# Halving the tail of the expert block: last combine, final gated sum, residual add and output store of the last chunk in two column halves

A Trainium2 kernel in raw Bass, reviewed for correctness before it was run.

## The reference

~~~python
import numpy as np
import jax
import jax.numpy as jnp
def _softmax(x, axis=-1):
    return jax.nn.softmax(x, axis=axis)
def _gelu(x):
    return jax.nn.gelu(x, approximate=True)
def _silu(x):
    return jax.nn.silu(x)
def _sigmoid(x):
    return jax.nn.sigmoid(x)
def _layernorm(x, axis=-1, eps=1e-05):
    m = jnp.mean(x, axis=axis, keepdims=True)
    v = jnp.var(x, axis=axis, keepdims=True)
    return (x - m) / jnp.sqrt(v + eps)
def _scatter_add(tgt, idx, src, axis=0):
    return tgt.at[idx].add(src)
def _segment_sum(src, seg, n):
    return jax.ops.segment_sum(src, seg, n)
kernel_name = 'mk_adaln_d1_jaxref_r8_123a10'
def setup_inputs(seed: int=0):
    np.random.seed(seed)
    _w = jnp.asarray
    def _L0_attn_setup():
        import jax, jax.numpy as jnp
        import numpy as np
        N_HEAD = 16
        PAGE_SIZE = 32
        ROPE_THETA = 10000.0
        def _rope_tables(T, D, dtype):
            inv = 1.0 / ROPE_THETA ** (np.arange(0, D, 2, dtype=np.float32) / D)
            ang = np.outer(np.arange(T, dtype=np.float32), inv)
            return (jnp.asarray(np.cos(ang), dtype), jnp.asarray(np.sin(ang), dtype))
        def _apply_rope(x, cos, sin):
            x1 = x[..., 0::2]
            x2 = x[..., 1::2]
            c = cos[None, :, None, :]
            s = sin[None, :, None, :]
            out = jnp.stack([x1 * c - x2 * s, x1 * s + x2 * c], axis=-1)
            return out.reshape(x.shape)
        key = jax.random.key(seed)
        ks = jax.random.split(key, 6)
        B, T, E = (2, 256, 128)
        L = E // 2
        sc = lambda fan: 1.0 / np.sqrt(fan)
        return {'x': jax.random.normal(ks[0], (B, T, E), jnp.float32), 'wq': jax.random.normal(ks[1], (E, E), jnp.float32) * sc(E), 'w_down': jax.random.normal(ks[2], (E, L), jnp.float32) * sc(E), 'wk_up': jax.random.normal(ks[3], (L, E), jnp.float32) * sc(L), 'wv_up': jax.random.normal(ks[4], (L, E), jnp.float32) * sc(L), 'wo': jax.random.normal(ks[5], (E, E), jnp.float32) * sc(E)}
    _L0_attn_in = _L0_attn_setup()
    def _L0_ffn_setup():
        import jax, jax.numpy as jnp
        import numpy as np
        B, S, H, F, E, R, TOPK = (4, 256, 128, 512, 4, 4, 2)
        def _more_forward(x, Wg, bg, W1, b1, W2, b2):
            b, s, h = x.shape
            cur = x
            for r in range(R):
                flat = cur.reshape(-1, h)
                logits = flat @ Wg[r] + bg[r]
                vals, idx = jax.lax.top_k(logits, TOPK)
                w = jax.nn.softmax(vals, axis=-1)
                cw = jnp.sum(jax.nn.one_hot(idx, E, dtype=flat.dtype) * w[..., None], axis=1)
                hmid = jax.nn.gelu(jnp.einsum('nh,ehf->enf', flat, W1) + b1[:, None, :])
                y = jnp.einsum('enf,efh->enh', hmid, W2) + b2[:, None, :]
                out = jnp.einsum('ne,enh->nh', cw, y)
                cur = cur + out.reshape(b, s, h)
            return cur
        key = jax.random.key(seed)
        ks = jax.random.split(key, 8)
        scale = 0.02
        return {'x': jax.random.normal(ks[0], (B, S, H), dtype=jnp.float32), 'Wg': jax.random.normal(ks[1], (R, H, E), dtype=jnp.float32) * scale, 'bg': jnp.zeros((R, E), dtype=jnp.float32), 'W1': jax.random.normal(ks[2], (E, H, F), dtype=jnp.float32) * scale, 'b1': jnp.zeros((E, F), dtype=jnp.float32), 'W2': jax.random.normal(ks[3], (E, F, H), dtype=jnp.float32) * scale, 'b2': jnp.zeros((E, H), dtype=jnp.float32)}
    _L0_ffn_in = _L0_ffn_setup()
    _L0_c = _w((lambda *s: np.random.randn(*s).astype(np.float32) * 0.05)(2, 128))
    _L0_wmod = _w((lambda *s: np.random.randn(*s).astype(np.float32) * 0.05)(128, 6 * 128) * 128 ** (-0.5))
    _d = {'L0_attn_x': _L0_attn_in['x'], 'L0_attn_wq': _L0_attn_in['wq'], 'L0_attn_w_down': _L0_attn_in['w_down'], 'L0_attn_wk_up': _L0_attn_in['wk_up'], 'L0_attn_wv_up': _L0_attn_in['wv_up'], 'L0_attn_wo': _L0_attn_in['wo'], 'L0_ffn_Wg': _L0_ffn_in['Wg'], 'L0_ffn_bg': _L0_ffn_in['bg'], 'L0_ffn_W1': _L0_ffn_in['W1'], 'L0_ffn_b1': _L0_ffn_in['b1'], 'L0_ffn_W2': _L0_ffn_in['W2'], 'L0_ffn_b2': _L0_ffn_in['b2'], 'L0_c': _L0_c, 'L0_wmod': _L0_wmod}
    _x0 = _d['L0_attn_x']
    _d['L0_attn_x'] = jax.random.normal(jax.random.fold_in(jax.random.key(seed), 1), (2, 1024, 128), dtype=_x0.dtype)
    del _x0
    return _d
def reference(L0_attn_x, L0_attn_wq, L0_attn_w_down, L0_attn_wk_up, L0_attn_wv_up, L0_attn_wo, L0_ffn_Wg, L0_ffn_bg, L0_ffn_W1, L0_ffn_b1, L0_ffn_W2, L0_ffn_b2, L0_c, L0_wmod):
    def _L0_attn_ref(x, wq, w_down, wk_up, wv_up, wo):
        import jax, jax.numpy as jnp
        import numpy as np
        N_HEAD = 16
        PAGE_SIZE = 32
        ROPE_THETA = 10000.0
        def _rope_tables(T, D, dtype):
            inv = 1.0 / ROPE_THETA ** (np.arange(0, D, 2, dtype=np.float32) / D)
            ang = np.outer(np.arange(T, dtype=np.float32), inv)
            return (jnp.asarray(np.cos(ang), dtype), jnp.asarray(np.sin(ang), dtype))
        def _apply_rope(x, cos, sin):
            x1 = x[..., 0::2]
            x2 = x[..., 1::2]
            c = cos[None, :, None, :]
            s = sin[None, :, None, :]
            out = jnp.stack([x1 * c - x2 * s, x1 * s + x2 * c], axis=-1)
            return out.reshape(x.shape)
        B, T, E = x.shape
        H = N_HEAD
        D = E // H
        q = (x @ wq).reshape(B, T, H, D)
        lat = x @ w_down
        k = (lat @ wk_up).reshape(B, T, H, D)
        v = (lat @ wv_up).reshape(B, T, H, D)
        cos, sin = _rope_tables(T, D, x.dtype)
        q = _apply_rope(q, cos, sin)
        k = _apply_rope(k, cos, sin)
        scale = 1.0 / jnp.sqrt(jnp.asarray(D, x.dtype))
        scores = jnp.einsum('bqhd,bkhd->bhqk', q, k) * scale
        pages = jnp.arange(T) // PAGE_SIZE
        allowed = pages[None, :] <= pages[:, None]
        scores = jnp.where(allowed[None, None], scores, jnp.finfo(scores.dtype).min)
        attn = jax.nn.softmax(scores, axis=-1)
        out = jnp.einsum('bhqk,bkhd->bqhd', attn, v).reshape(B, T, E)
        return out @ wo
    def _L0_ffn_ref(x, Wg, bg, W1, b1, W2, b2):
        import jax, jax.numpy as jnp
        import numpy as np
        B, S, H, F, E, R, TOPK = (4, 256, 128, 512, 4, 4, 2)
        def _more_forward(x, Wg, bg, W1, b1, W2, b2):
            b, s, h = x.shape
            cur = x
            for r in range(R):
                flat = cur.reshape(-1, h)
                logits = flat @ Wg[r] + bg[r]
                vals, idx = jax.lax.top_k(logits, TOPK)
                w = jax.nn.softmax(vals, axis=-1)
                cw = jnp.sum(jax.nn.one_hot(idx, E, dtype=flat.dtype) * w[..., None], axis=1)
                hmid = jax.nn.gelu(jnp.einsum('nh,ehf->enf', flat, W1) + b1[:, None, :])
                y = jnp.einsum('enf,efh->enh', hmid, W2) + b2[:, None, :]
                out = jnp.einsum('ne,enh->nh', cw, y)
                cur = cur + out.reshape(b, s, h)
            return cur
        return _more_forward(x, Wg, bg, W1, b1, W2, b2)
    x = L0_attn_x
    mod = (_silu(L0_c) @ L0_wmod).reshape(L0_c.shape[0], 6, 1, -1)
    sa, ca, ga, sb, cb, gb = (mod[:, 0], mod[:, 1], mod[:, 2], mod[:, 3], mod[:, 4], mod[:, 5])
    ga = (2 * (ga >= 0) - 1) * jnp.maximum(jnp.abs(ga), 0.25)
    gb = (2 * (gb >= 0) - 1) * jnp.maximum(jnp.abs(gb), 0.25)
    h = _layernorm(x, axis=-1) * (1 + ca) + sa
    x = x + ga * _L0_attn_ref(h, L0_attn_wq, L0_attn_w_down, L0_attn_wk_up, L0_attn_wv_up, L0_attn_wo)
    h = _layernorm(x, axis=-1) * (1 + cb) + sb
    x = x + gb * _L0_ffn_ref(h, L0_ffn_Wg, L0_ffn_bg, L0_ffn_W1, L0_ffn_b1, L0_ffn_W2, L0_ffn_b2)
    return x
_drawn_inputs = setup_inputs
def setup_inputs(seed=0):
    import zlib
    import numpy as np
    out = dict(_drawn_inputs(seed))
    spreads = {'L0_ffn_bg': (0.0, 0.484), 'L0_ffn_b1': (0.0, 0.625), 'L0_ffn_b2': (0.0, 0.1)}
    factors = {}
    for name, (base, spread) in spreads.items():
        noise = np.random.default_rng([zlib.crc32(name.encode()), seed]).standard_normal(out[name].shape)
        drawn = base * np.exp(spread * noise) if base else spread * noise
        out[name] = jnp.asarray(drawn.astype(out[name].dtype))
    for name, factor in factors.items():
        out[name] = (out[name] * factor).astype(out[name].dtype)
    return out
~~~

## The kernel before

This version passed the check below.

Parts that the change does not touch are left out, as marked.

~~~python
import concourse.bass as bass
import numpy as np
from concourse import mybir
from contextlib import ExitStack
F32 = mybir.dt.float32
F32R = mybir.dt.float32r
BF16 = mybir.dt.bfloat16
I32 = mybir.dt.int32
ALU = mybir.AluOpType
ACT = mybir.ActivationFunctionType
AX = mybir.AxisListType
P = 128
B, T, E = 2, 1024, 128
NH, D = 16, 8
LAT = 64
NE, R, FF = 4, 4, 512
PAGE = 32
TOK = B * T
NT = TOK // P
CH = 512
NCH = TOK // CH
TPC = CH // P
JB = T // P
TPB = T // CH
HG = 4
NG = NH // HG
GROUPS = B * NG
SLOTS = 3
SCALE = float(D) ** -0.5
EPS = 1e-5
ROOT_GUESS = 1597463007
ROOT_STEPS = 3
Q_PIECE = [0, 0, 1]
K_PIECE = [0, 1, 0]
TERMS = len(Q_PIECE)
HROWS = 32
ROW_MAX = TERMS * D
ROW_PAGE = ROW_MAX + 2
ROW_END = ROW_PAGE + 4
NPAGE = T // PAGE
PPB = P // PAGE
MASKED = -3.0e38
UNITS = [
# ... lines 44 to 54 left out
NU = len(UNITS)
FIRST_UNIT = [0, 3]
LAST_UNIT = [2, NU - 1]
BINS = [
# ... lines 59 to 69 left out
PAIRS = HG // 2
NBINS = len(BINS) * PAIRS
LEAD = 4
TURN_AFTER = 2 * PAIRS
PARTS = 3
PAIR_HEADS = [2, 0]
BUSY, BUSY_LAST = 256, 3
BUSY_PREP, BUSY_START, BUSY_TURN = 5, 1, 1
BUSY_SHORT, BUSY_FULL = 2, 2
# ... lines 79 to 85 left out
SCORE_PIECES = [cut(ROW_PAGE, ROW_END, [(j, off, q0, nq, P if j // TPC == c else 0, True) for j, off, q0, nq in blocks])
                for c, blocks in UNITS]
BIN_PIECES = [cut(ROW_MAX, ROW_END, [(t, x * keys, k0, keys, P if k0 + keys == (t + 1) * P else 0, False)
                                     for x, (t, k0) in enumerate(blocks)])
              for blocks, keys, _, _ in BINS]
MOST_PIECES = max(len(p) for p in SCORE_PIECES + BIN_PIECES)
class Mem:
    def __init__(self, nc, stack):
        self.nc, self.stack = nc, stack
    def sb(self, name, shape, dt=F32):
        return self.stack.enter_context(self.nc.sbuf_tensor(name, shape, dt))
    def ps(self, name, shape, dt=F32):
        return self.stack.enter_context(self.nc.psum_tensor(name, shape, dt))
    def sem(self, name):
        return self.stack.enter_context(self.nc.semaphore(name))
def adaln_block(nc, w, out):
    with ExitStack() as stack:
        m = Mem(nc, stack)
        m.w, m.out = w, out
        m.qp = nc.dram_tensor("q_rows", (GROUPS, HG, HROWS, T), F32).ap()
        m.kp = nc.dram_tensor("k_rows", (GROUPS, HG, HROWS, T), F32).ap()
# ... lines 107 to 127 left out
        with ExitStack() as upto_attention:
# ... lines 129 to 145 left out
            m.cur_hi, m.cur_lo = m.pieces[0][:, :, 0, :], m.pieces[0][:, :, 1, :]
            m.cwb = [m.pieces[1][:, 2 * s:2 * s + 2, :, :].bitcast(F32).rearrange("p c x n -> p (c x) n") for s in range(2)]
            with ExitStack() as part:
                attention(nc, m, Mem(nc, part))
            with ExitStack() as part:
                ffn(nc, m, Mem(nc, part))
def root_guess(nc, link, m, tiles):
    ve, rstd, nw = m.ve[:, tiles, :], m.rstd[:, tiles, :], m.nw[:, tiles, :]
    link(nc.vector.tensor_scalar(ve, m.mv[:, tiles, 1:2], EPS, None, ALU.add))
    link(nc.vector.tensor_scalar(nw.bitcast(I32), ve.bitcast(I32), 1, None, ALU.arith_shift_right))
    return nc.vector.tensor_scalar(rstd.bitcast(I32), nw.bitcast(I32), -1, ROOT_GUESS, ALU.mult, ALU.add)
def root_refine(eng, link, m, tiles):
    ve, rstd, nw = m.ve[:, tiles, :], m.rstd[:, tiles, :], m.nw[:, tiles, :]
    for _ in range(ROOT_STEPS):
        link(eng.tensor_tensor(nw, rstd, rstd, ALU.mult))
        link(eng.tensor_tensor(nw, nw, ve, ALU.mult))
        link(eng.tensor_scalar(nw, nw, -0.5, 1.5, ALU.mult, ALU.add))
        link(eng.tensor_tensor(rstd, rstd, nw, ALU.mult))
def chunk_tiles(c):
    return slice(TPC * c, TPC * (c + 1))
def scaled(eng, m, dst, t):
    return eng.tensor_scalar(dst[:, t, :], m.x[:, t, :], m.mv[:, t, 0:1], m.rstd[:, t, :], ALU.subtract, ALU.mult)
def load_group(sp, m, g, s):
    for dst, src in ((m.ks[s], m.kp), (m.qs[s], m.qp)):
# ... lines 170 to 177 left out
def prep(nc, m, l):
# ... lines 179 to 206 left out
    with nc.Block() as block:
# ... lines 208 to 274 left out
        def _(v):
# ... lines 276 to 296 left out
            def rotate(c):
                tab = slice(CH * (c % 2), CH * (c % 2) + CH)
                for side, (ready, pp) in enumerate(((q_ok, pq), (k_ok, pk))):
                    n = 2 * c + side
                    v.wait_ge(ready, c + 1)
                    nc.vector.tensor_tensor(rc[side][:, :], pp[0][:, :], cos[:, tab], ALU.mult)
                    s = nc.vector.tensor_tensor(rs[side][:, :], pp[1][:, :], sin[:, tab], ALU.mult)
                    s.then_inc(rot_read, 1)
                    v.wait_ge(rot_read, n + 1)
                    if c >= 2:
                        v.wait_ge(piece0, n - 3)
                        v.wait_ge(piece1, n - 3)
                    nc.vector.tensor_tensor(ro[side][:, c % 2, :], rc[side][:, :], rs[side][:, :], ALU.add).then_inc(rot, 1)
            v.wait_ge(exp_c, 1)
            link(nc.vector.tensor_scalar(ce[:, :], ce[:, :], 1.0, None, ALU.add))
            link(nc.vector.reciprocal(ce[:, :], ce[:, :]))
            nc.vector.tensor_tensor(sc[:, :], ct[:, :], ce[:, :], ALU.mult).then_inc(silu_c, 1)
            moments([0])
            normed(0)
            v.wait_ge(mods, 1)
            link(nc.vector.tensor_copy(m.modc[:, :, :], pmod[:, 0:6 * B].rearrange("p (i b) -> p i b", b=B)))
            for i in (1, 4):
                s = nc.vector.tensor_scalar(m.modc[:, i, :], m.modc[:, i, :], 1.0, None, ALU.add)
            s.then_inc(mod_read, 1)
            v.wait_ge(in_w, 64)
            for dst, src in ((wqs, wq), (wks, wk)):
                pd, ps = (a[:, :].rearrange("p (i two) -> p i two", two=2) for a in (dst, src))
                nc.vector.tensor_scalar(pd[:, :, 0:1], ps[:, :, 1:2], -1.0, None, ALU.mult)
                s = nc.vector.tensor_copy(pd[:, :, 1:2], ps[:, :, 0:1])
            s.then_inc(swap_ok, 1)
# ... lines 327 to 338 left out
        def _(pe):
# ... lines 340 to 343 left out
            for b in range(B):
                mm = nc.tensor.matmul(pmod[:, E + b * E:E + (b + 1) * E], sc[:, b:b + 1].broadcast_to([P, P]),
                                      wmod[:, 2 * E:3 * E], start=True, stop=True)
            mm.then_inc(mods, 1)
            def turn(c):
                pe.wait_ge(xn_ok, c + 1)
                if c >= 2:
                    pe.wait_ge(h_ok, c - 1)
                for i in range(TPC):
                    mm = nc.tensor.transpose(turned[c % 2][:, i * P:(i + 1) * P], xn[:, TPC * c + i, :], m.ident[:, :])
                mm.then_inc(turn_ok, 1)
            turn(0)
            pe.wait_ge(swap_ok, 1)
            for c in range(NCH):
# ... lines 358 to 374 left out
                for i in range(TPC):
                    mm = nc.tensor.matmul(pmod[:, i * P:(i + 1) * P], lat[:, c % 2, i * P:(i + 1) * P], wv[:, :],
                                          start=True, stop=True)
                mm.then_inc(v_ok, 1)
                if c == 0:
                    turn(1)
            for _ in range(BUSY_PREP):
                nc.tensor.matmul(turned[0][:, :], m.ident[:, :], m.cur[:, 0, :], start=True, stop=True)
def attention(nc, m, l):
    ST_RING, PROBS, MX_RING = 3, 3, 2
# ... lines 385 to 407 left out
    CHAIN = 3
    STEPS = GROUPS * NU
    MAXIMA = NBINS * GROUPS + GROUPS
    FIRST_TILE = STEPS - NU - LEAD + 2
    heads, turned, added = [mx[:, i, 0, :] for i in range(2)], mx[:, 0, 1, 0:P], mx[:, 1, 1, 0:E]
    TILES = 3 * TPC
    NORM_STEP = 10
# ... lines 415 to 418 left out
    def bin_at(g, n):
        return n if g == 0 else NBINS + (NBINS + 1) * (g - 1) + n + (n >= TURN_AFTER)
    def turn_at(g):
        return NBINS + (NBINS + 1) * g + (TURN_AFTER if g + 1 < GROUPS else 0)
    def turn_due(m_unit):
        g, u = divmod(m_unit, NU)
        return g - 1 if 1 <= g <= GROUPS and u == TURN_AFTER // PAIRS - 1 else None
    with nc.Block() as block:
        @block.sync
        def _(sp):
# ... lines 429 to 444 left out
            sp.dma_start(m.b1[:, :, :], m.w["b1"]).then_inc(small_in, 16)
            sp.dma_start(m.b2[:, :], m.w["b2"]).then_inc(small_in, 16)
            sp.dma_start(m.tri[:, :, :, :], m.w["tri"]).then_inc(small_in, 16)
            sp.wait_ge(m.pieces_out, 16 * NCH * 2 * TERMS)
# ... lines 449 to 539 left out
        def _(v):
# ... lines 541 to 575 left out
            def bounded(g, t, s):
                link(nc.vector.tensor_scalar(t, g, -1.0, None, ALU.mult))
                link(nc.vector.tensor_tensor(t, t, g, ALU.max))
                link(nc.vector.tensor_scalar(t, t, 0.25, None, ALU.max))
                link(nc.vector.tensor_scalar(s, g, 0.0, 2.0, ALU.is_ge, ALU.mult))
                link(nc.vector.tensor_scalar(s, s, -1.0, None, ALU.add))
                link(nc.vector.tensor_tensor(t, t, s, ALU.mult))
            def divide(t):
                v.wait_ge(heads_ok, t + 1)
# ... lines 585 to 589 left out
                nc.vector.tensor_tensor(att[:, t % 2, :, :], o[:, :, 0:D],
                                        rec[:, t % 2, :, :].broadcast_to([P, NH, D]), ALU.mult).then_inc(att_ok, 1)
            def keep_turned(t):
                v.wait_ge(back_ok, t + 1)
# ... lines 594 to 596 left out
            def residual(t):
                v.wait_ge(add_ok, t + 1)
                nc.vector.tensor_tensor(m.x[:, t, :], m.x[:, t, :], added, ALU.add).then_inc(x_ok, 1)
                v.wait_ge(x_ok, t + 1)
                nc.vector.bn_stats(m.stats[:, t, :], m.x[:, t, :]).then_inc(stat_ok, 1)
# ... lines 602 to 608 left out
            for b in range(B):
                nc.vector.tensor_tensor(m.wog[:, b, :], m.wo[:, :], gt[:, b, :], ALU.mult).then_inc(wog_ok, 1)
                nc.vector.tensor_scalar(m.gbd[:, b, :], m.ident[:, :], bt[:, b:b + 1], None, ALU.mult)
            for step in range(TILES + 3):
                if step < TILES:
# ... lines 614 to 623 left out
        def _(pe):
# ... lines 625 to 632 left out
            def score(k, h, x):
                g, u = divmod(k, NU)
                s, n, r0, c = g % SLOTS, HG * k + h, HROWS * h, UNITS[u][0]
                rows, j, off, q, w = SCORE_PIECES[u][x]
                mm = nc.tensor.matmul(st[:, n % ST_RING, off:off + w], m.ks[s][r0:r0 + rows, j * P:(j + 1) * P],
                                      m.qs[s][r0:r0 + rows, c * CH + q:c * CH + q + w], start=True, stop=True)
                if x == len(SCORE_PIECES[u]) - 1:
                    mm.then_inc(st_done, 1)
            def bin_room(g, n):
                at = bin_at(g, n)
# ... lines 643 to 646 left out
            def bin_piece(g, n, x):
# ... lines 648 to 650 left out
                for i in range(2):
                    r0 = HROWS * (PAIR_HEADS[pair] + i)
                    mm = nc.tensor.matmul(mx[:, at % MX_RING, i, off:off + w], m.qs[s][r0:r0 + rows, t * P:(t + 1) * P],
                                          m.ks[s][r0:r0 + rows, k0:k0 + w], start=True, stop=True)
                if x == len(BIN_PIECES[b]) - 1:
                    mm.then_inc(bin_full, 1)
            def fill_bin(g, n):
                bin_room(g, n)
                for x in range(len(BIN_PIECES[n // PAIRS])):
                    bin_piece(g, n, x)
            def keep_busy(k, slot):
                keys = m.ks[k // NU % SLOTS]
                for i in range(BUSY_SHORT if k < NU or k % NU in LAST_UNIT else BUSY_FULL):
                    nc.tensor.matmul(mx[:, slot, i, :], keys[:, 0:P], keys[:, 0:CH], start=True, stop=True)
            def keep_busy_late(k):
# ... lines 666 to 687 left out
            def weigh(k):
# ... lines 689 to 696 left out
                for j, off, q0, nq in blocks:
                    for h in range(HG):
                        mm = nc.tensor.matmul(ov[32 * h:32 * h + 32, q0:q0 + nq],
                                              vs[s][:, j, h, :], probs[k % PROBS][:, h, off:off + nq],
                                              start=u in FIRST_UNIT, stop=u in LAST_UNIT,
                                              skip_group_check=True)
                mm.then_inc(pv_done, 1)
            def turn_maxima(g):
                at = turn_at(g)
# ... lines 706 to 710 left out
            def to_tokens(t):
# ... lines 712 to 717 left out
                for hg in range(NG):
                    mm = nc.tensor.transpose(heads[heads_use(t) % 2][:, hg * P:(hg + 1) * P],
                                             m.ovs[:, b * NG + hg, c, i * P:(i + 1) * P], m.ident[:, :])
                mm.then_inc(heads_ok, 1)
            def back(t):
                pe.wait_ge(att_ok, t + 1)
# ... lines 724 to 734 left out
            def normed():
                pe.wait_ge(xn_ok, TPC)
                pe.wait_ge(att_ok, NORM_STEP)
                for i in range(TPC):
                    mm = nc.tensor.transpose(heads[(NORM_STEP + 1) % 2][:, i * P:(i + 1) * P], xn[:, i, :], m.ident[:, :])
                mm.then_inc(ht_ok, 1)
            def project(step):
                if 0 <= step < TILES:
# ... lines 743 to 759 left out
            for k in range(STEPS):
# ... lines 761 to 763 left out
                if k >= 1:
                    weigh(k - 1)
                else:
                    for _ in range(BUSY_FULL):
                        nc.tensor.matmul(ov[:, :], m.ks[0][:, 0:P], m.ks[0][:, 0:CH], start=True, stop=True)
# ... lines 769 to 775 left out
def ffn(nc, m, l):
    Q = FF // P
    K = NE * Q
    CHUNKS = R * NCH
    N = CHUNKS * K
    AHEAD, RING = 3, 4
    m.gates = nc.dram_tensor("gate_rows", (2, NE * TPC, P), F32).ap()
    cur_hi, cur_lo, cwb = m.cur_hi, m.cur_lo, m.cwb
    gel = [l.sb(f"gel{i}", [P, CH]) for i in range(RING)]
    gel_hi = [l.sb(f"gel_hi{i}", [P, CH], F32R) for i in range(RING)]
    gel_lo = [l.sb(f"gel_lo{i}", [P, CH], F32R) for i in range(RING)]
    part = l.sb("part", [P, 2, CH])
    log = l.sb("log", [P, TPC, NE])
    ge, gt = l.sb("at_least", [P, TPC, NE, NE]), l.sb("above", [P, TPC, NE, NE])
# ... lines 790 to 797 left out
    cur_ok, hi_ok, hid_ok, gel_ok, lo_ok, y_ok = (
        l.sem(n) for n in ("cur_ok", "hi_ok", "hid_ok", "gel_ok", "lo_ok", "y_ok"))
    log_ok, gap_ok, th_ok, cw_ok, turn_ok, cwt_ok, part_ok, add_ok, chain = (
        l.sem(n) for n in ("log_ok", "gap_ok", "th_ok", "cw_ok", "pcw_ok", "cwt_ok", "part_ok", "addf_ok", "chain"))
    gate_out = l.sem("gate_out")
    gate_in = [l.sem(f"gate_in{i}") for i in range(2)]
    last_ok, out_ok, stored = (l.sem(n) for n in ("last_ok", "out_ok", "stored"))
    heads_ok, rec_ok, att_ok, back_ok, att_sb, wo_ok, x_ok, stat_ok = (
        l.sem(n) for n in ("headsf_ok", "recf_ok", "attf_ok", "backf_ok", "attf_sb", "wof_ok", "xf_ok", "statf_ok"))
    guess, var_ok, refined, xn_ok, ht_ok, h_ok = (
        l.sem(n) for n in ("guessf", "varf_ok", "refinedf", "xnf_ok", "htf_ok", "hf_ok"))
    LINKS = 10
    def split_step(n):
        return n // K, n % K // Q, n % Q
    FIRST = 3 * TPC
    TO_TOKENS = [6, 8, 12, 17]
    DIVIDE = [7, 9, 13, 18]
    BACK = [8, 14, 18, 22]
    TURNED = [9, 15, 19, 23]
    WO = [10, 16, 20, 24]
    RESIDUAL = [11, 17, 21, 25]
    GUESS = 26
    SCALED = {2: 5, 3: 29}
    LINKS_ROOT = 4 * ROOT_STEPS
    FIRST_COMBINE = 6
    NORMED = {1: 1, 2: 10, 3: 31}
    HIDDEN = {1: 2, 2: 11, 3: 32}
    START = {0: -1, 1: 4, 2: 15, 3: 33, 4: 44}
    RANKS, TANH, WEIGHTS = (1, 3, 4, 5), 6, 7
    LAST = 28
# ... lines 828 to 833 left out
    heads, turned, added = plog, pcw[:, 0:P], pcw[:, P:P + E]
    def last_bank(c):
        return pcw if c % 2 else plog
    with nc.Block() as block:
        @block.tensor
        def _(pe):
# ... lines 840 to 851 left out
            def down(n):
                k, e, q = split_step(n)
                if q == 0 and NE * k + e >= 2:
                    pe.wait_ge(part_ok, NE * k + e - 1)
                pe.wait_ge(lo_ok, n + 1)
                o, x, first, last = y[e % 2][:, :], e * Q + q, q == 0, q == Q - 1
# ... lines 858 to 860 left out
            def logits(k):
# ... lines 862 to 870 left out
                for i in range(TPC):
                    mm = nc.tensor.matmul(plog[:, i * NE:(i + 1) * NE], m.cur[:, c, i * P:(i + 1) * P],
                                          m.wg[:, r, :], start=True, stop=True)
                mm.then_inc(log_ok, 1)
            def turn(k):
                pe.wait_ge(cw_ok, k + 1)
                if k >= 1:
                    pe.wait_ge(cwt_ok, k)
                if k in (1, 2):
                    pe.wait_ge(x_ok, 1 if k == 1 else 4)
                nc.tensor.transpose(pcw[0:NE * TPC, 0:P], cw[:, :, :].rearrange("p e t -> p (e t)"),
                                    m.ident[:, :]).then_inc(turn_ok, 1)
            def normed(c):
                if c == 1:
                    pe.wait_ge(chain, 1)
                else:
                    pe.wait_ge(att_ok, 2 if c == 2 else 4)
                pe.wait_ge(xn_ok, TPC * c)
                for i in range(TPC):
                    mm = nc.tensor.transpose(plog[:, i * P:(i + 1) * P], m.xn[:, TPC * c + i, :], m.ident[:, :])
                mm.then_inc(ht_ok, 1)
            def to_tokens(i):
                if i in (0, 3):
                    pe.wait_ge(chain, LINKS * (1 if i == 0 else 2) + 1)
                elif i == 1:
                    pe.wait_ge(att_ok, 1)
                else:
                    pe.wait_ge(h_ok, 2)
                for hg in range(NG):
                    mm = nc.tensor.transpose(heads[:, hg * P:(hg + 1) * P],
                                             m.ovs[:, NG + hg, 1, i * P:(i + 1) * P], m.ident[:, :])
                mm.then_inc(heads_ok, 1)
            def back(i):
                pe.wait_ge(att_ok, i + 1)
                if i < 2:
                    pe.wait_ge(cwt_ok, i + 1)
                else:
                    pe.wait_ge(x_ok, i)
                nc.tensor.transpose(turned, m.att[:, i % 2, :, :].rearrange("p h d -> p (h d)"),
                                    m.ident[:, :]).then_inc(back_ok, 1)
            def wo(i):
                pe.wait_ge(att_sb, i + 1)
                nc.tensor.matmul(added, m.att_t[:, i % 2, :], m.wog[:, B - 1, :], start=True, stop=True).then_inc(wo_ok, 1)
            def last(c):
                pe.wait_ge(add_ok, NE * (CHUNKS - NCH + c + 1))
                if c == 0:
                    pe.wait_ge(gap_ok, CHUNKS)
                elif c == 1:
                    pe.wait_ge(cwt_ok, CHUNKS)
                else:
                    pe.wait_ge(out_ok, c - 1)
                for i in range(TPC):
                    mm = nc.tensor.matmul(last_bank(c)[:, i * P:(i + 1) * P], m.cur[:, c, i * P:(i + 1) * P],
                                          m.gbd[:, c // 2, :], start=True, stop=True)
                mm.then_inc(last_ok, 1)
            def last_sum():
                c = NCH - 1
                pe.wait_ge(add_ok, NE * CHUNKS - 1)
                pe.wait_ge(out_ok, c - 1)
                for i in range(TPC):
                    nc.tensor.matmul(last_bank(c)[:, i * P:(i + 1) * P], m.cur[:, c, i * P:(i + 1) * P],
                                     m.gbd[:, c // 2, :], start=i == 0, stop=False, skip_group_check=True)
                pe.wait_ge(part_ok, NE * CHUNKS)
                for i in range(TPC):
                    mm = nc.tensor.matmul(last_bank(c)[:, i * P:(i + 1) * P], part[:, (NE - 1) % 2, i * P:(i + 1) * P],
                                          m.gbd[:, c // 2, :], start=False, stop=True, skip_group_check=True)
                mm.then_inc(last_ok, 1)
            def events(n):
                for c, at in NORMED.items():
                    if at == n:
                        normed(c)
                for i in range(TPC):
                    if WO[i] == n:
                        wo(i)
                    if TO_TOKENS[i] == n:
                        to_tokens(i)
                    if BACK[i] == n:
                        back(i)
                for k in range(CHUNKS):
                    if start(k) == n:
                        logits(k)
                    if turn_step(k) == n:
                        turn(k)
                    if k >= CHUNKS - NCH and K * k + LAST == n:
                        last(k - (CHUNKS - NCH))
            for n in range(AHEAD):
                up(n)
                if n == 0:
                    logits(0)
            for n in range(N):
                if n + AHEAD < N:
                    up(n + AHEAD)
                events(n)
                down(n)
            last_sum()
        @block.scalar
        def _(act):
            def gelu(n):
                k, e, q = split_step(n)
                act.wait_ge(hid_ok, n + 1)
                if n >= RING:
                    act.wait_ge(y_ok, n - RING + 1)
                bias = m.b1[:, e, q:q + 1]
                nc.scalar.activation(gel[n % RING][:, :], hid[n % RING][:, :], ACT.Gelu_apprx_tanh, bias=bias)
                nc.scalar.activation(gel_hi[n % RING][:, :], hid[n % RING][:, :], ACT.Gelu_apprx_tanh,
                                     bias=bias).then_inc(gel_ok, 1)
            def tanh(k):
                act.wait_ge(gap_ok, k + 1)
                nc.scalar.activation(th[:, :, :], gap[:, :, :], ACT.Tanh).then_inc(th_ok, 1)
# ... lines 980 to 989 left out
            def events(n):
                for c, at in HIDDEN.items():
                    if at == n:
                        hidden(c)
                for k in range(1, CHUNKS):
                    if start(k) + TANH == n:
                        tanh(k)
                for k in range(CHUNKS):
                    if keep_step(k) == n:
                        keep(k)
# ... lines 1000 to 1006 left out
        def _(v):
# ... lines 1008 to 1015 left out
                    ins.then_inc(chain, 1)
                    v.wait_ge(chain, LINKS * k + at[0])
                return link
            def ranks(k, stage):
                link = linker(k, [0, 3, 5, 7][stage])
                if stage == 0:
                    v.wait_ge(log_ok, k + 1)
                    link(nc.vector.tensor_tensor(log[:, :, :], plog[:, 0:TPC * NE].rearrange("p (t e) -> p t e", e=NE),
                                                 m.bg[:, k // NCH, :, :].broadcast_to([P, TPC, NE]), ALU.add))
                    other = log[:, :, :].rearrange("p t (e j) -> p t e j", e=1).broadcast_to([P, TPC, NE, NE])
                    own = log[:, :, :].rearrange("p t (e j) -> p t e j", j=1).broadcast_to([P, TPC, NE, NE])
                    link(nc.vector.tensor_tensor(ge[:, :, :, :], other, own, ALU.is_ge))
                    link(nc.vector.tensor_tensor(gt[:, :, :, :], other, own, ALU.is_gt))
                if stage == 1:
                    tri = [m.tri[:, i:i + 1, :, :].broadcast_to([P, TPC, NE, NE]) for i in range(2)]
                    nc.vector.tensor_tensor(ge[:, :, :, :], ge[:, :, :, :], tri[0], ALU.mult)
                    link(nc.vector.tensor_tensor(gt[:, :, :, :], gt[:, :, :, :], tri[1], ALU.mult))
                    link(nc.vector.tensor_tensor(ge[:, :, :, :], ge[:, :, :, :], gt[:, :, :, :], ALU.add))
                if stage == 2:
                    link(nc.vector.tensor_reduce(rank[:, :, :], ge[:, :, :, :], AX.X, ALU.add))
                    nc.vector.tensor_scalar(half[:, :, :], rank[:, :, :], 1.5, 0.5, ALU.is_lt, ALU.mult)
                    link(nc.vector.tensor_scalar(hdiff[:, :, :], rank[:, :, :], 0.5, None, ALU.is_lt))
                if stage == 3:
                    link(nc.vector.tensor_tensor(hdiff[:, :, :], hdiff[:, :, :], half[:, :, :], ALU.subtract))
                    link(nc.vector.tensor_tensor(dl[:, :, :], hdiff[:, :, :], log[:, :, :], ALU.mult))
                    nc.vector.tensor_reduce(gap[:, :, :], dl[:, :, :], AX.X, ALU.add).then_inc(gap_ok, 1)
            def weights(k):
                link = linker(k, LINKS - 1)
                v.wait_ge(th_ok, k + 1)
                if k >= 1:
                    v.wait_ge(turn_ok, k)
                by_token = cw[:, :, :].rearrange("p e t -> p t e")
                link(nc.vector.tensor_tensor(by_token, hdiff[:, :, :], th[:, :, :].broadcast_to([P, TPC, NE]),
                                             ALU.mult))
                nc.vector.tensor_tensor(by_token, by_token, half[:, :, :], ALU.add).then_inc(cw_ok, 1)
            def combine(k, e):
                n = NE * k + e
                v.wait_ge(y_ok, Q * (n + 1))
                if e == 0:
                    v.wait_ge(gate_in[k % 2], 16 * (k // 2 + 1))
                if n >= 2:
                    v.wait_ge(add_ok, n - 1)
                nc.vector.scalar_tensor_tensor(out=part[:, e % 2, :], in0=y[e % 2][:, :], scalar=m.b2[:, e:e + 1],
                                               in1=cwb[k % 2][:, e, :], op0=ALU.add, op1=ALU.mult).then_inc(part_ok, 1)
            def result(c):
                v.wait_ge(last_ok, c + 1)
                xs = m.x[:, TPC * c:TPC * (c + 1), :]
                nc.vector.tensor_tensor(xs, xs, last_bank(c)[:, :].rearrange("p (t e) -> p t e", e=E),
                                        ALU.add).then_inc(out_ok, 1)
            def divide(i):
                v.wait_ge(heads_ok, i + 1)
                if i >= 2:
                    v.wait_ge(back_ok, i - 1)
                o = heads[:, :].rearrange("p (h r) -> p h r", r=32)
                nc.vector.reciprocal(m.rec[:, i % 2, :, :], o[:, :, D:D + 1]).then_inc(rec_ok, 1)
                v.wait_ge(rec_ok, i + 1)
                nc.vector.tensor_tensor(m.att[:, i % 2, :, :], o[:, :, 0:D],
                                        m.rec[:, i % 2, :, :].broadcast_to([P, NH, D]), ALU.mult).then_inc(att_ok, 1)
            def keep_turned(i):
                v.wait_ge(back_ok, i + 1)
                if i >= 2:
                    v.wait_ge(wo_ok, i - 1)
                nc.vector.tensor_copy(m.att_t[:, i % 2, :], turned).then_inc(att_sb, 1)
            def residual(i):
                t = FIRST + i
                v.wait_ge(wo_ok, i + 1)
                nc.vector.tensor_tensor(m.x[:, t, :], m.x[:, t, :], added, ALU.add).then_inc(x_ok, 1)
                v.wait_ge(x_ok, i + 1)
                nc.vector.bn_stats(m.stats[:, t, :], m.x[:, t, :]).then_inc(stat_ok, 1)
            def scale(c):
                if c >= 2:
                    v.wait_ge(refined, LINKS_ROOT * (c - 1))
                for t in range(TPC * c, TPC * (c + 1)):
                    scaled(nc.vector, m, m.xn, t).then_inc(xn_ok, 1)
            def root():
                links = [0]
                def link(ins):
                    links[0] += 1
                    ins.then_inc(guess, 1)
                    v.wait_ge(guess, links[0])
                v.wait_ge(stat_ok, TPC)
                for t in range(FIRST, FIRST + TPC):
                    last = nc.vector.bn_aggr(m.mv[:, t, :], m.stats[:, t, :])
                link(last)
                root_guess(nc, link, m, chunk_tiles(NCH - 1)).then_inc(var_ok, 1)
            def events(n):
                for i in range(TPC):
                    if DIVIDE[i] == n:
                        divide(i)
                    if TURNED[i] == n:
                        keep_turned(i)
# ... lines 1107 to 1110 left out
                for c, at in SCALED.items():
                    if at == n:
                        scale(c)
                for k in range(1, CHUNKS):
                    for stage, at in enumerate(RANKS):
                        if start(k) + at == n:
                            ranks(k, stage)
                    if start(k) + WEIGHTS == n:
                        weights(k)
                    if k >= CHUNKS - NCH and K * k + LAST == n - 1:
                        result(k - (CHUNKS - NCH))
            scale(1)
            for stage in range(len(RANKS)):
# ... lines 1124 to 1136 left out
        def _(pool):
# ... lines 1138 to 1152 left out
                nc.gpsimd.tensor_tensor(cur_lo[:, c, :], m.cur[:, c, :], cur_hi[:, c, :],
                                        ALU.subtract).then_inc(cur_ok, 1)
            def accumulate(k, e):
                c, n = k % NCH, NE * k + e
                pool.wait_ge(part_ok, n + 1)
                if n >= 1:
                    pool.wait_ge(add_ok, n)
                nc.gpsimd.tensor_tensor(m.cur[:, c, :], m.cur[:, c, :], part[:, e % 2, :],
                                        ALU.add).then_inc(add_ok, 1)
            norm(2)
            parts(1)
            for k in range(CHUNKS):
                for e in range(NE):
                    if NE * k + e < NE * CHUNKS - 1:
                        accumulate(k, e)
                    if (k, e) == (0, 2):
                        parts(2)
                    if (k, e) == (1, 1):
                        norm(3)
                if k == 1:
                    parts(3)
                    parts(4)
                if 1 <= k and k + NCH < CHUNKS:
                    pool.wait_ge(add_ok, NE * (k + 1))
                    parts(k + NCH)
        @block.sync
        def _(sp):
            def spread(k):
                s = k % 2
                sp.wait_ge(cwt_ok, k + 1)
                if k >= 2:
                    sp.wait_ge(gate_in[s], 16 * (k // 2))
                sp.dma_start(m.gates[s], cwt[:, :]).then_inc(gate_out, 16)
                sp.wait_ge(gate_out, 16 * (k + 1))
                if k >= 2:
                    sp.wait_ge(part_ok, NE * (k - 1))
                sp.dma_start(cwb[s][:, :, :].rearrange("p e n -> p (e n)"),
                             m.gates[s].rearrange("(a r) p -> a (r p)", a=1).broadcast_to([P, NE * CH]))\
                    .then_inc(gate_in[s], 16)
            for k in range(CHUNKS):
                spread(k)
            for c in range(NCH):
                sp.wait_ge(out_ok, c + 1)
                sp.dma_start(m.out.rearrange("b (t p) e -> p (b t) e", p=P)[:, TPC * c:TPC * (c + 1), :],
                             m.x[:, TPC * c:TPC * (c + 1), :]).then_inc(stored, 16)
            sp.wait_ge(stored, 16 * NCH)
def constants():
    inv = 1.0 / 10000.0 ** (np.arange(0, D, 2, dtype=np.float32) / D)
    ang = np.outer(np.arange(T, dtype=np.float32), inv)
    pair = np.arange(P) % D // 2
    page = np.arange(T) // PAGE % PPB
    own = np.arange(PPB)[:, None]
    k_rows = np.zeros((HROWS - ROW_MAX, T), np.float32)
    k_rows[0:2] = 1.0
    k_rows[2:2 + PPB] = page[None, :] == own
    q_rows = np.zeros((HROWS - ROW_MAX, T), np.float32)
    q_rows[2:2 + PPB] = np.where(page[None, :] < own, MASKED, 0.0)
    j, e = np.arange(NE)[None, :], np.arange(NE)[:, None]
    return {
        "cos": np.ascontiguousarray(np.cos(ang).T[pair]),
        "sin": np.ascontiguousarray(np.sin(ang).T[pair]),
        "ident": np.eye(P, dtype=np.float32),
        "k_rows": k_rows,
        "q_rows": q_rows,
        "tri": np.broadcast_to(np.stack([j < e, j > e]).astype(np.float32), (P, 2, NE, NE)).copy(),
    }
_INS = {
    "x": "L0_attn_x", "wq": "L0_attn_wq", "w_down": "L0_attn_w_down", "wk_up": "L0_attn_wk_up",
    "wv_up": "L0_attn_wv_up", "wo": "L0_attn_wo", "Wg": "L0_ffn_Wg", "bg": "L0_ffn_bg", "W1": "L0_ffn_W1",
    "b1": "L0_ffn_b1", "W2": "L0_ffn_W2", "b2": "L0_ffn_b2", "c": "L0_c", "wmod": "L0_wmod",
}
def kernel(**inputs):
    import concourse.bacc as bacc
    from concourse.bass_utils import run_bass_kernel_spmd
    nc = bacc.Bacc("TRN2", target_bir_lowering=False, num_devices=1)
    arrays, dram = {}, {}
    given = {name: np.ascontiguousarray(inputs[full]) for name, full in _INS.items()}
    given["c"] = np.ascontiguousarray(given["c"].T)
    given["Wg"] = np.ascontiguousarray(given["Wg"].transpose(1, 0, 2))
    given["bg"] = np.ascontiguousarray(np.broadcast_to(given["bg"][None, :, None, :], (P, R, 1, NE)))
    given["b1"] = np.ascontiguousarray(given["b1"].reshape(NE, FF // P, P).transpose(2, 0, 1))
    given["b2"] = np.ascontiguousarray(given["b2"].T)
    for name, a in {**given, **constants()}.items():
        arrays[f"in_{name}"] = a
        dram[name] = nc.dram_tensor(f"in_{name}", a.shape, mybir.dt.from_np(a.dtype), kind="ExternalInput").ap()
    out = nc.dram_tensor("out", (B, T, E), F32, kind="ExternalOutput").ap()
    adaln_block(nc, dram, out)
    return run_bass_kernel_spmd(nc, [arrays], core_ids=[0]).results[0]["out"]
~~~

## The change

The end of the kernel is a serial chain: the last combine on VectorE, four gating matmuls, the residual add, then the store. The change cuts this chain into two halves of 256 columns (two token tiles) for the last chunk only. TensorE can then start on the first half of `part` while VectorE computes the second, and the first half's residual add and store can start early. Semaphore targets on `part_ok`, `last_ok`, `out_ok` and `stored` each grow by one step to count the extra half.

~~~diff
--- before.py
+++ after.py
@@ -929,13 +929,15 @@
                 pe.wait_ge(out_ok, c - 1)
                 for i in range(TPC):
                     nc.tensor.matmul(last_bank(c)[:, i * P:(i + 1) * P], m.cur[:, c, i * P:(i + 1) * P],
                                      m.gbd[:, c // 2, :], start=i == 0, stop=False, skip_group_check=True)
-                pe.wait_ge(part_ok, NE * CHUNKS)
                 for i in range(TPC):
+                    if i % 2 == 0:
+                        pe.wait_ge(part_ok, NE * CHUNKS + i // 2)
                     mm = nc.tensor.matmul(last_bank(c)[:, i * P:(i + 1) * P], part[:, (NE - 1) % 2, i * P:(i + 1) * P],
                                           m.gbd[:, c // 2, :], start=False, stop=True, skip_group_check=True)
-                mm.then_inc(last_ok, 1)
+                    if i % 2 == 1:
+                        mm.then_inc(last_ok, 1)
             def events(n):
                 for c, at in NORMED.items():
                     if at == n:
                         normed(c)
@@ -1054,15 +1056,20 @@
                 if e == 0:
                     v.wait_ge(gate_in[k % 2], 16 * (k // 2 + 1))
                 if n >= 2:
                     v.wait_ge(add_ok, n - 1)
-                nc.vector.scalar_tensor_tensor(out=part[:, e % 2, :], in0=y[e % 2][:, :], scalar=m.b2[:, e:e + 1],
-                                               in1=cwb[k % 2][:, e, :], op0=ALU.add, op1=ALU.mult).then_inc(part_ok, 1)
+                W = CH if n + 1 < NE * CHUNKS else CH // 2
+                for x in range(0, CH, W):
+                    nc.vector.scalar_tensor_tensor(out=part[:, e % 2, x:x + W], in0=y[e % 2][:, x:x + W],
+                                                   scalar=m.b2[:, e:e + 1], in1=cwb[k % 2][:, e, x:x + W],
+                                                   op0=ALU.add, op1=ALU.mult).then_inc(part_ok, 1)
             def result(c):
-                v.wait_ge(last_ok, c + 1)
-                xs = m.x[:, TPC * c:TPC * (c + 1), :]
-                nc.vector.tensor_tensor(xs, xs, last_bank(c)[:, :].rearrange("p (t e) -> p t e", e=E),
-                                        ALU.add).then_inc(out_ok, 1)
+                W = TPC if c < NCH - 1 else TPC // 2
+                for x in range(0, TPC, W):
+                    v.wait_ge(last_ok, c + 1 + x // W)
+                    xs = m.x[:, TPC * c + x:TPC * c + x + W, :]
+                    nc.vector.tensor_tensor(xs, xs, last_bank(c)[:, x * P:(x + W) * P].rearrange("p (t e) -> p t e", e=E),
+                                            ALU.add).then_inc(out_ok, 1)
             def divide(i):
                 v.wait_ge(heads_ok, i + 1)
                 if i >= 2:
                     v.wait_ge(back_ok, i - 1)
@@ -1191,12 +1198,15 @@
                     .then_inc(gate_in[s], 16)
             for k in range(CHUNKS):
                 spread(k)
             for c in range(NCH):
-                sp.wait_ge(out_ok, c + 1)
-                sp.dma_start(m.out.rearrange("b (t p) e -> p (b t) e", p=P)[:, TPC * c:TPC * (c + 1), :],
-                             m.x[:, TPC * c:TPC * (c + 1), :]).then_inc(stored, 16)
-            sp.wait_ge(stored, 16 * NCH)
+                W = TPC if c < NCH - 1 else TPC // 2
+                for x in range(0, TPC, W):
+                    t = TPC * c + x
+                    sp.wait_ge(out_ok, c + 1 + x // W)
+                    sp.dma_start(m.out.rearrange("b (t p) e -> p (b t) e", p=P)[:, t:t + W, :],
+                                 m.x[:, t:t + W, :]).then_inc(stored, 16)
+            sp.wait_ge(stored, 16 * (NCH + 1))
 def constants():
     inv = 1.0 / 10000.0 ** (np.arange(0, D, 2, dtype=np.float32) / D)
     ang = np.outer(np.arange(T, dtype=np.float32), inv)
     pair = np.arange(P) % D // 2
~~~

## The check

The check is the build for the chip, then a run in the instruction-level simulator with its race detector on. The run must end, and the outputs must be finite and agree with the reference within bounds. The ways it can end:

A. it passes
B. a data race: two accesses to the same memory (SBUF, PSUM or DRAM) that nothing orders, a PSUM bank conflict among them
C. a semaphore race: a wait that different increments can meet, or an increment or clear that is not ordered with a wait and can change what the wait sees
D. deadlock or hang: instructions wait on each other for ever, whether the build finds the cycle, the simulator stops, or the run times out
E. NaN or inf turns up in an output or on the way
F. wrong values: finite, but they differ from the reference by more than the check allows
G. a read of memory that was never written or still holds another tile's data, or an access out of bounds
H. the build refuses the kernel: no space, an operand or instruction that the hardware rules do not allow, or a check of the builder such as low-precision accumulation
I. the chip stops the program with an error

## The review, before the run

Constants: `NE`=4, `CHUNKS`=16, `NCH`=4, `TPC`=4, `CH`=512, `P`=128, so `NE * CHUNKS` is 64.

**`part_ok`.** Combines n=0..62 give 63 increments. n=63 takes `W`=256 and gives 64, then 65. `last_sum` waits for 64 at i=0 and 65 at i=2. Matmuls i=0,1 read `part` columns 0..255, the first half; i=2,3 read 256..511. The other waits top out at 63 (`accumulate`), 62 (`down`) and 56 (`spread`). VectorE is the only incrementer. Safe.

**`last_ok`.** `last(0..2)` gives 3. `last(3)` would sit at step 16*15+28=268, past N=256, so it never runs. `last_sum` gives 4 after i=1 and 5 after i=3. `result(3)` waits for 4, then 5. Safe as counting.

**`out_ok` and `stored`.** `out_ok` reaches 5, and the store waits are 4 and 5. `last_sum` needs 2, which is `result(1)`, the previous reader of `pcw`. Five stores give 80 = `16 * (NCH + 1)`. Only the full total is awaited, so stores in flight together do no harm.

**SBUF overlap.** VectorE writes `part[:, 1, 256:512]` while TensorE reads columns 0..255: disjoint bytes. The two stores and the two adds use `m.x` tiles 12..13 and 14..15, also disjoint.

**Shapes.** `last_bank(c)[:, x * P:(x + W) * P]` is 256 columns for x=0 and x=2, rearranged to [P,2,128] to match `xs`. The `cwb` and `y` slices are [P,256]. These are fine.

**Accumulation bits.** Only the first matmul has `start=i == 0`. The other tiles find clear bits and overwrite, then the `part` matmuls accumulate. The order is unchanged, and no `start=True` falls between the halves. Values and numerics are as before.

**PSUM bank of the final sum: the least trusted place.** `last_bank(3)` is `pcw`, since 3 % 2 = 1. All four tiles are 128 fp32 columns of that one 2 KiB bank, on all 128 partitions.

The end now runs like this:
- VectorE: combine half 0 (`part_ok` 64), combine half 1 (65), wait `last_ok` >= 4, read `pcw[:, 0:256]`.
- TensorE: wait 64, matmuls i=0,1 (`last_ok` 4), wait 65, matmuls i=2,3 write `pcw[:, 256:512]` (`last_ok` 5).

The first-half residual add waits only for matmul i=1. Matmuls i=2,3 wait only for the second combine half, which precedes that add in VectorE's own stream. No edge goes from the add (`out_ok` 4) to i=2, and none from i=3 to the add. A VectorE read and TensorE writes of the same bank and quadrants are therefore unordered.

The overlap is real in time too. By the time `last_ok` is 4, the second combine half is done or nearly so. TensorE then starts i=2 just as VectorE starts reading.

Disjoint columns do not help. The Trainium skill's PSUM page says two engines in one bank and 32-partition quadrant collide whatever the columns, and that this raises an error and corrupts reads.

The old code avoided this, because its single `last_ok` came after i=3. Elsewhere the kernel guards by bank: `turn(k)` writes `pcw` columns 0..127 yet waits `x_ok` for k in (1, 2), so that `residual` has finished reading `added` in columns 128..255.

A repair would put the second half in another free bank, such as `plog` once `result(2)` is done. Delaying i=2 until `out_ok` 4 would also work but loses some overlap.

The second combine half reads `y[1]`, which TensorE no longer writes, so there is no conflict there.

A pass would need a checker that compares only byte ranges in PSUM.

Chances: A 0.10, B 0.84, C 0.01, D 0.01, E 0.005, F 0.015, G 0.01, H 0.005, I 0.005.

Forecast: B.

## The result

The version failed with a data race.

~~~text
PsumBankConflict: PSUM bank conflict (core 0): DVE READ(pcw) and the earlier PE WRITE(pcw) both use PSUM bank 7, partitions 0-31, and nothing orders them: the earlier instruction is PE instruction #3532 and engine DVE is only synchronized with PE instructions through #3530. Two engines may not access one 2048-byte PSUM bank within the same 32-partition quadrant at the same time, reads included and whether or not their bytes overlap (here partitions 0-127 on PE and 0-127 on DVE): the bank is one single-ported RAM per partition and the hardware does not arbitrate. On trn2 the NEFF runs to completion and NRT reports TRAINIUM_NC_ERROR_TYPE_PSUM_COLLISION (NRT_EXEC_COMPLETED_WITH_ERR, code 1004), a colliding read can return corrupted data and a colliding Activation or DVE write is mostly dropped; measured for every pairing of a PE write, an Activation read or write and a DVE read or write in one block, clean across quadrants and across banks. Order the two with a semaphore wait, or put them on different banks. (neuron-cc's scheduler fences such pairs, in a pass concourse does not run; Tile serializes the accesses to each PSUM bank.)
Prior Instruction I-6729 :  PE Matmult out=[dt.float32@pcw_set+384:[[512, 128], [1, 128]]] in=[dt.float32@gb_diag_set+128:[[256, 128], [1, 128]], dt.float32@part_set+896:[[1024, 128], [1, 128]]] start_tensor_calc=False stop_tensor_calc=True tile_size=(128, 128) tile_position=(0, 0)  update:S[last_ok]++1
Current Instruction I-9065 : DVE TensorTensor wait:S[last_ok]>=4 out=[dt.float32@x_sb_set+1536:[[2048, 128], [1, 256]]] in=[dt.float32@x_sb_set+1536:[[2048, 128], [1, 256]], dt.float32@pcw_set:[[512, 128], [1, 256]]] op=AluOpType.add  update:S[out_ok]++1
~~~

## The repair

A later version passed the same check. Against the failing version:

~~~diff
--- before.py
+++ after.py
@@ -920,26 +920,27 @@
                 else:
                     pe.wait_ge(out_ok, c - 1)
                 for i in range(TPC):
                     mm = nc.tensor.matmul(last_bank(c)[:, i * P:(i + 1) * P], m.cur[:, c, i * P:(i + 1) * P],
                                           m.gbd[:, c // 2, :], start=True, stop=True)
                 mm.then_inc(last_ok, 1)
             def last_sum():
                 c = NCH - 1
                 pe.wait_ge(add_ok, NE * CHUNKS - 1)
-                pe.wait_ge(out_ok, c - 1)
+                pe.wait_ge(out_ok, c)
                 for i in range(TPC):
-                    nc.tensor.matmul(last_bank(c)[:, i * P:(i + 1) * P], m.cur[:, c, i * P:(i + 1) * P],
-                                     m.gbd[:, c // 2, :], start=i == 0, stop=False, skip_group_check=True)
+                    nc.tensor.matmul(last_bank(c - i // 2)[:, i * P:(i + 1) * P], m.cur[:, c, i * P:(i + 1) * P],
+                                     m.gbd[:, c // 2, :], start=i % 2 == 0, stop=False, skip_group_check=True)
                 for i in range(TPC):
                     if i % 2 == 0:
                         pe.wait_ge(part_ok, NE * CHUNKS + i // 2)
-                    mm = nc.tensor.matmul(last_bank(c)[:, i * P:(i + 1) * P], part[:, (NE - 1) % 2, i * P:(i + 1) * P],
+                    mm = nc.tensor.matmul(last_bank(c - i // 2)[:, i * P:(i + 1) * P],
+                                          part[:, (NE - 1) % 2, i * P:(i + 1) * P],
                                           m.gbd[:, c // 2, :], start=False, stop=True, skip_group_check=True)
                     if i % 2 == 1:
                         mm.then_inc(last_ok, 1)
             def events(n):
                 for c, at in NORMED.items():
                     if at == n:
                         normed(c)
                 for i in range(TPC):
                     if WO[i] == n:
@@ -1061,19 +1062,19 @@
                 for x in range(0, CH, W):
                     nc.vector.scalar_tensor_tensor(out=part[:, e % 2, x:x + W], in0=y[e % 2][:, x:x + W],
                                                    scalar=m.b2[:, e:e + 1], in1=cwb[k % 2][:, e, x:x + W],
                                                    op0=ALU.add, op1=ALU.mult).then_inc(part_ok, 1)
             def result(c):
                 W = TPC if c < NCH - 1 else TPC // 2
                 for x in range(0, TPC, W):
                     v.wait_ge(last_ok, c + 1 + x // W)
                     xs = m.x[:, TPC * c + x:TPC * c + x + W, :]
-                    nc.vector.tensor_tensor(xs, xs, last_bank(c)[:, x * P:(x + W) * P].rearrange("p (t e) -> p t e", e=E),
+                    nc.vector.tensor_tensor(xs, xs, last_bank(c - x // W)[:, x * P:(x + W) * P].rearrange("p (t e) -> p t e", e=E),
                                             ALU.add).then_inc(out_ok, 1)
             def divide(i):
                 v.wait_ge(heads_ok, i + 1)
                 if i >= 2:
                     v.wait_ge(back_ok, i - 1)
                 o = heads[:, :].rearrange("p (h r) -> p h r", r=32)
                 nc.vector.reciprocal(m.rec[:, i % 2, :, :], o[:, :, D:D + 1]).then_inc(rec_ok, 1)
                 v.wait_ge(rec_ok, i + 1)
                 nc.vector.tensor_tensor(m.att[:, i % 2, :, :], o[:, :, 0:D],
~~~

## Which parts matter

Each of these was run through the same check:

- only the part of the repair at lines 929 to 932 (from `pe.wait_ge(out_ok, c - 1)`) of the failing version: failed with a data race, as before
- only the part of the repair at lines 936 to 936 (from `mm = nc.tensor.matmul(last_bank(c)[:, i * P:(i + 1) * P], part[:, (NE `) of the failing version: passed the check
- only the part of the repair at lines 1070 to 1070 (from `nc.vector.tensor_tensor(xs, xs, last_bank(c)[:, x * P:(x + W) * P].rea`) of the failing version: failed with a data race, as before

## Why

The fault is in how `last_sum` and `result` share one PSUM bank after the split. `last_bank(c)` is `pcw if c % 2 else plog`. For the last chunk c is 3, so all four 128-column tiles of the final sum lie in `pcw`, one 2 KiB bank over 128 partitions.

In the version before, `last_sum` raised `last_ok` once, after the matmul of i=3, and `result(3)` waited for it. Every TensorE write of the bank was over before VectorE read it. The change raises `last_ok` after i=1 (value 4) and again after i=3 (value 5). The first half of `result(3)` now waits only for 4.

The order of events:
- VectorE finishes the second half of the last combine, so `part_ok` is 65.
- TensorE may now issue i=2 and i=3 into `pcw` columns 256..511.
- VectorE, released by `last_ok` 4, may read `pcw` columns 0..255.

No wait joins the last two steps. TensorE's only new wait is `pe.wait_ge(part_ok, NE * CHUNKS + i // 2)`, and the combine that meets it precedes that read in VectorE's stream.

The tool's operands match. `pcw_set+384` is the i=3 output, and `part_set+896` is 512+384, the i=3 slice of `part[:, 1, :]`. The reader has `S[last_ok]>=4` and `x_sb_set+1536`, which is 12*128, the first tile of chunk 3. "only synchronized with PE instructions through #3530" agrees with i=1 being #3530 and i=3 being #3532, if waits carry no number of their own. The bytes are disjoint; the bank is not.

The repair puts tiles 2 and 3 in `last_bank(c - i // 2)`, which is `plog`. The second half of `result` reads `last_bank(c - x // W)`, also `plog`. VectorE then reads `pcw` while TensorE writes `plog`, and the second read waits for `last_ok` 5.

`start=i % 2 == 0` gives the second bank its own clearing matmul. Without it, i=3 would add onto what the i=3 matmul of `last(2)` left in `plog`; that matmul's `start=True` had cleared the bits of the other columns, so i=2 would overwrite. `pe.wait_ge(out_ok, c)` makes TensorE wait for `result(2)`, the previous reader of `plog`. Whether an earlier wait already gave that order cannot be told from the lines printed; dropping it is not run.

The part runs single out line 936, the `part` matmul. Alone it passes, because it takes the `part` writes of i=2 and i=3 out of `pcw`. The parts at 929 to 932 and at 1070 alone still race, because those two writes stay in `pcw`.

Line 936 alone silences the check rather than curing the kernel. With it, the last expert's `part` for tiles 14 and 15 goes to `plog`, while `result` still reads `pcw`. Those tiles get `m.cur` without its last addend, since `accumulate` stops at 63 increments. The run passed, so the missing term stayed within the check's bounds, or the check did not see it; the bounds are not shown. The three parts together give the right sum, and none of them is unrelated to the fault.

It is not shown whether the two accesses overlapped in simulated time or were only unordered.

## On a chip

Yes, it can do harm whenever the two accesses overlap. The PSUM page of the Trainium skill measured a TensorE write against a VectorE read in one bank and quadrant, disjoint columns included: the run ends with status 1004 and the read can return wrong data. That these two instructions would overlap on every run is not shown.

## The review in hindsight

The forecast was right, and the deciding step was to ask which bank each half uses rather than which bytes: "All four tiles are 128 fp32 columns of that one 2 KiB bank". It then looked for an edge in each direction and found none: "No edge goes from the add (`out_ok` 4) to i=2, and none from i=3 to the add." The tool named the same pair, and the repair took the first remedy the review offered, a second bank in `plog` after `result(2)`.

One claim went further than the evidence: "The overlap is real in time too." No timing was worked out, and the tool says only that nothing orders the two. The missing edge was enough for the forecast.

## What to carry to other kernels

When a producer's single signal is split so that a consumer on another engine starts early, check PSUM by bank and quadrant, not by columns: the second half's writes may share the bank that the first half's reader now opens. Give each half its own bank, with its own `start` matmul and a wait for that bank's previous reader. Then check that every writer and reader moved together: here moving one matmul line alone passed the check, although by the code two tiles lost a term.
